# Start-up reordered: loads interleaved, tile 0's graph layer peeled out of the loops and run ahead of the query/key fold, exp moved one step later

A Trainium2 kernel in raw Bass, reviewed for correctness before it was run.

## The reference

~~~python
import numpy as np
import jax
import jax.numpy as jnp
def _softmax(x, axis=-1):
    return jax.nn.softmax(x, axis=axis)
def _gelu(x):
    return jax.nn.gelu(x, approximate=True)
def _silu(x):
    return jax.nn.silu(x)
def _sigmoid(x):
    return jax.nn.sigmoid(x)
def _layernorm(x, axis=-1, eps=1e-05):
    m = jnp.mean(x, axis=axis, keepdims=True)
    v = jnp.var(x, axis=axis, keepdims=True)
    return (x - m) / jnp.sqrt(v + eps)
def _scatter_add(tgt, idx, src, axis=0):
    return tgt.at[idx].add(src)
def _segment_sum(src, seg, n):
    return jax.ops.segment_sum(src, seg, n)
kernel_name = 'mk_adj_ffn_d1_adj_r2_a2baca'
def setup_inputs(seed: int=0):
    np.random.seed(seed)
    _w = jnp.asarray
    def _rec_inputs():
        import jax
        import jax.numpy as jnp
        _gk = jax.random.key(seed)
        x = -0.0002928 + 1 * jax.random.normal(jax.random.fold_in(_gk, 1), (3327, 256), jnp.float32)
        _a = jax.random.bernoulli(jax.random.fold_in(_gk, 2), 0.00240457, (3327, 3327))
        adj = _a.astype(jnp.int32)
        return (x, adj)
    x, adj = _rec_inputs()
    def _L0_gnn_setup():
        import jax, jax.numpy as jnp
        import numpy as np
        N, D_IN, D_OUT = (4096, 256, 256)
        key = jax.random.key(seed)
        ks = jax.random.split(key, 8)
        scale_in = 1.0 / np.sqrt(D_IN)
        scale_cat = 1.0 / np.sqrt(2 * D_OUT)
        return {'x': jax.random.normal(ks[0], (N, D_IN), dtype=jnp.float32), 'adj': jax.random.randint(ks[1], (N, N), 0, 2, dtype=jnp.int32), 'W_self': jax.random.uniform(ks[2], (D_IN, D_OUT), jnp.float32, -scale_in, scale_in), 'b_self': jax.random.uniform(ks[3], (D_OUT,), jnp.float32, -scale_in, scale_in), 'W_nb': jax.random.uniform(ks[4], (D_IN, D_OUT), jnp.float32, -scale_in, scale_in), 'b_nb': jax.random.uniform(ks[5], (D_OUT,), jnp.float32, -scale_in, scale_in), 'W_comb': jax.random.uniform(ks[6], (2 * D_OUT, D_OUT), jnp.float32, -scale_cat, scale_cat), 'b_comb': jax.random.uniform(ks[7], (D_OUT,), jnp.float32, -scale_cat, scale_cat)}
    _L0_gnn_all = _L0_gnn_setup()
    _L0_gnn_in = {k: v for k, v in _L0_gnn_all.items() if k in ('W_self', 'b_self', 'W_nb', 'b_nb', 'W_comb', 'b_comb')}
    del _L0_gnn_all
    def _L0_ffn_setup():
        import jax, jax.numpy as jnp
        import numpy as np
        N_DIM = 256
        HEADS = 8
        NUM_EXPERTS = 32768
        NUM_KEYS = 128
        DIM_KEY = 128
        TOPK = 16
        SCALE = 0.02
        key = jax.random.key(seed)
        k0, k1, k2, k3, k4 = jax.random.split(key, 5)
        x = jax.random.normal(k0, (1, 1024, N_DIM), dtype=jnp.float32)
        W_q = jax.random.normal(k1, (N_DIM, 2 * HEADS * DIM_KEY), dtype=jnp.float32) * SCALE
        keys = jax.random.normal(k2, (HEADS, NUM_KEYS, 2, DIM_KEY), dtype=jnp.float32) * SCALE
        down_embed = jax.random.normal(k3, (NUM_EXPERTS, N_DIM), dtype=jnp.float32) * SCALE
        up_embed = jax.random.normal(k4, (NUM_EXPERTS, N_DIM), dtype=jnp.float32) * SCALE
        return {'x': x, 'W_q': W_q, 'keys': keys, 'down_embed': down_embed, 'up_embed': up_embed}
    _L0_ffn_all = _L0_ffn_setup()
    _L0_ffn_in = {k: v for k, v in _L0_ffn_all.items() if k in ('W_q', 'keys', 'down_embed', 'up_embed')}
    del _L0_ffn_all
    return {'x': x, 'adj': adj, 'L0_gnn_W_self': _L0_gnn_in['W_self'], 'L0_gnn_b_self': _L0_gnn_in['b_self'], 'L0_gnn_W_nb': _L0_gnn_in['W_nb'], 'L0_gnn_b_nb': _L0_gnn_in['b_nb'], 'L0_gnn_W_comb': _L0_gnn_in['W_comb'], 'L0_gnn_b_comb': _L0_gnn_in['b_comb'], 'L0_ffn_W_q': _L0_ffn_in['W_q'], 'L0_ffn_keys': _L0_ffn_in['keys'], 'L0_ffn_down_embed': _L0_ffn_in['down_embed'], 'L0_ffn_up_embed': _L0_ffn_in['up_embed']}
def reference(x, adj, L0_gnn_W_self, L0_gnn_b_self, L0_gnn_W_nb, L0_gnn_b_nb, L0_gnn_W_comb, L0_gnn_b_comb, L0_ffn_W_q, L0_ffn_keys, L0_ffn_down_embed, L0_ffn_up_embed):
    import jax
    import jax.numpy as jnp
    def _L0_gnn_ref(x, adj, W_self, b_self, W_nb, b_nb, W_comb, b_comb):
        import jax, jax.numpy as jnp
        import numpy as np
        N, D_IN, D_OUT = (4096, 256, 256)
        mask = (adj > 0).astype(x.dtype)
        deg = jnp.sum(mask, axis=1, keepdims=True)
        agg = mask @ x / jnp.maximum(deg, 1.0)
        self_f = x @ W_self + b_self
        nb_f = agg @ W_nb + b_nb
        combined = jnp.concatenate([self_f, nb_f], axis=-1)
        out = combined @ W_comb + b_comb
        return jax.nn.relu(out)
    def _L0_ffn_ref(x, W_q, keys, down_embed, up_embed):
        import jax, jax.numpy as jnp
        import numpy as np
        N_DIM = 256
        HEADS = 8
        NUM_EXPERTS = 32768
        NUM_KEYS = 128
        DIM_KEY = 128
        TOPK = 16
        SCALE = 0.02
        b, n, d = x.shape
        q = (x @ W_q).reshape(b, n, 2, HEADS, DIM_KEY).transpose(2, 0, 1, 3, 4)
        sim = jnp.einsum('pbnhd,hkpd->pbnhk', q, keys)
        sx, ix = jax.lax.top_k(sim[0], TOPK)
        sy, iy = jax.lax.top_k(sim[1], TOPK)
        all_scores = (sx[..., :, None] + sy[..., None, :]).reshape(b, n, HEADS, TOPK * TOPK)
        scores, pk_idx = jax.lax.top_k(all_scores, TOPK)
        w_down = down_embed[pk_idx]
        w_up = up_embed[pk_idx]
        h = jnp.einsum('bnd,bnhkd->bnhk', x, w_down)
        h = jax.nn.gelu(h, approximate=False)
        h = jax.nn.softmax(scores, axis=-1) * h
        return jnp.einsum('bnhk,bnhkd->bnd', h, w_up)
    x = x + _L0_gnn_ref(_layernorm(x, axis=-1), adj, L0_gnn_W_self, L0_gnn_b_self, L0_gnn_W_nb, L0_gnn_b_nb, L0_gnn_W_comb, L0_gnn_b_comb)
    x = x + _L0_ffn_ref(_layernorm(x, axis=-1)[None], L0_ffn_W_q, L0_ffn_keys, L0_ffn_down_embed, L0_ffn_up_embed)[0]
    return x
_drawn_inputs = setup_inputs
def setup_inputs(seed=0):
    import zlib
    import numpy as np
    out = dict(_drawn_inputs(seed))
    spreads = {}
    factors = {'L0_gnn_b_self': 6.226,
     'L0_gnn_b_nb': 5.268,
     'L0_gnn_b_comb': 3.171,
     'L0_ffn_W_q': 8.0,
     'L0_ffn_keys': 8.0,
     'L0_ffn_down_embed': 8.0,
     'L0_ffn_up_embed': 8.0}
    for name, (base, spread) in spreads.items():
        noise = np.random.default_rng([zlib.crc32(name.encode()), seed]).standard_normal(out[name].shape)
        drawn = base * np.exp(spread * noise) if base else spread * noise
        out[name] = jnp.asarray(drawn.astype(out[name].dtype))
    for name, factor in factors.items():
        out[name] = (out[name] * factor).astype(out[name].dtype)
    return out
~~~

## The kernel before

This version passed the check below.

~~~python
from contextlib import ExitStack
import numpy as np
import concourse.bass as bass
from concourse import mybir
from concourse.alu_op_type import AluOpType as ALU
ACT = mybir.ActivationFunctionType
AX = mybir.AxisListType
F32, F16, BF16, I32 = mybir.dt.float32, mybir.dt.float16, mybir.dt.bfloat16, mybir.dt.int32
P = 128
D = 256
KD = D // P
HEADS, KEYS, TOPK = 8, 128, 16
EPS = 1e-5
UP = 2048.0
TAKEN = -(2.0 ** 127)
RECTS = [(0, 1, 16), (1, 1, 8), (2, 2, 5), (4, 4, 3), (8, 8, 1)]
SLOTS = [(i0 + a) * TOPK + b for i0, ni, nj in RECTS for a in range(ni) for b in range(nj)]
S = len(SLOTS)
assert all(i * TOPK + j in SLOTS for i in range(TOPK) for j in range(TOPK) if (i + 1) * (j + 1) <= TOPK)
def graph_and_experts(nc, x, adj_t, wself_t, wnb_t, wcomb, bcols, bcomb, wq_t, keys_t, down_t, up, out):
    N = x.shape[0]
    T = (N + P - 1) // P
    LAST = N - (T - 1) * P
    CA = 20
    PH = 2 * HEADS
    assert T % 2 == 0
    GROUPS = [(T * g // 4, T * (g + 1) // 4) for g in range(4)]
    with ExitStack() as ctx:
        def sb(name, shape, dt=F32):
            return ctx.enter_context(nc.sbuf_tensor(name, shape, dt))
        def psum(name, shape, dt=F32):
            return ctx.enter_context(nc.psum_tensor(name, shape, dt))
        def sem(name):
            return ctx.enter_context(nc.semaphore(name))
        xs = sb("xs", [P, T, D])
        hi = sb("hi", [P, T, D + 2], F16)
        lo = sb("lo", [P, T, D], F16)
        x1 = sb("x1", [P, T, D])
        wsim = sb("wsim", [P, KD, PH * KEYS])
        wab = sb("wab", [P, 4, D])
        cpart = sb("cpart", [1, 3, D], BF16)
        cbias = sb("cbias", [3, D], BF16)
        up_rows = sb("up_rows", [3, P], BF16)
        down_sb = sb("down_sb", [P, KD, S])
        up_sb = sb("up_sb", [S, D])
        ident = sb("ident", [P, P])
        neg_half = sb("neg_half", [P, T])
        eps = sb("eps", [P, T])
        minus_one = sb("minus_one", [P, 1])
        gelu_all = sb("gelu_all", [P, T, S])
        wn_in = sb("wn_in", [P, KD, D])
        b_in = sb("b_in", [P, 4])
        bc_in = sb("bc_in", [1, D])
        x1_flat = x1[:].rearrange("p t d -> p (t d)")
        wq_in = x1_flat[:, 0:PH * D].rearrange("p (q d) -> p q d", q=PH)
        keys_in = x1_flat[:, PH * D:PH * (D + KEYS)].rearrange("p (q k) -> p q k", q=PH)
        ws_in = x1_flat[:, PH * (D + KEYS):PH * (D + KEYS) + KD * D].rearrange("p (k d) -> p k d", k=KD)
        wc_in = gelu_all[:].rearrange("p t s -> p (t s)")[:, 0:4 * D].rearrange("p (k d) -> p k d", k=4)
        st6 = sb("st6", [P, T, 6])
        mv = sb("mv", [P, T, 2])
        rs0 = sb("rs0", [P, T])
        rs1 = sb("rs1", [P, T])
        rs2 = sb("rs2", [P, T])
        raw = sb("raw", [P, 2, T, P], I32)
        inv = sb("inv", [P, CA, P], BF16)
        mask = sb("mask", [P, 2, T, P], F16)
        deg1 = sb("deg1", [P, 2])
        rdeg = sb("rdeg", [P, 2])
        aggn = sb("aggn", [P, D])
        xs_cur = sb("xs_cur", [P, 2, D])
        x_cur = sb("x_cur", [P, 2, D])
        lhs4 = sb("lhs4", [P, 4, P])
        r1 = sb("r1", [P, D])
        st6b = sb("st6b", [P, 6])
        mvb = sb("mvb", [P, 2])
        veps = sb("veps", [P, 1])
        rstd = sb("rstd", [P, 1])
        x2 = sb("x2", [P, D])
        x2t = sb("x2t", [P, KD, P])
        sim_sb = sb("sim_sb", [P, 2, PH, KEYS])
        cvec = sim_sb[0:1, 0, 0:6].rearrange("p (n a) k -> p n (a k)", n=3)
        hpair = sb("hpair", [P, 2, S])
        rest = sb("rest", [P, 4, KEYS])
        s16 = sb("s16", [P, 2, 2, HEADS, TOPK])
        cand = sb("cand", [P, 2, HEADS, S])
        top = sb("top", [P, HEADS, TOPK])
        drop = sb("drop", [P, HEADS, TOPK])
        e16 = sb("e16", [P, HEADS, TOPK])
        taken = sb("taken", [P, HEADS, S])
        rem1 = sb("rem1", [P, HEADS, S])
        rem2 = sb("rem2", [P, HEADS, S])
        below = sb("below", [P, HEADS, S])
        e1 = sb("e1", [P, HEADS, S])
        sel = sb("sel", [P, HEADS, S])
        zsum = sb("zsum", [P, HEADS])
        zrec = sb("zrec", [P, HEADS])
        prob = sb("prob", [P, HEADS, S])
        half4, half2 = sel[:, 0:4], sel[:, 4:6]
        coef = sb("coef", [P, S])
        w = sb("w", [P, S])
        wt = sb("wt", [S, P])
        up_keep = sb("up_keep", [P, D])
        out_sb = sb("out_sb", [P, 2, D])
        agg_ps = [psum(f"agg_ps{b}", [P, 512]) for b in range(2)]
        tp_ps = psum("tp_ps", [P, 4, P])
        ob_bank = psum("ob_bank", [P, 512])
        ob_ps = ob_bank[:, 0:D]
        sim_ps = [psum(f"sim_ps{b}", [P, 4, KEYS]) for b in range(2)]
        tp2_ps = psum("tp2_ps", [P, 512])
        up_ps = psum("up_ps", [P, 512])
        h_ps, wt_ps = tp2_ps[:, D:D + S], up_ps[0:S, D:D + P]
        x_in = [sem(f"x_in{g}") for g in range(len(GROUPS))]
        fold_in, small_in, expert_in = sem("fold_in"), sem("small_in"), sem("expert_in")
        filled, ident_ready, zeroed = sem("filled"), sem("ident_ready"), sem("zeroed")
        stat_steps, stats_x, rstd_x = sem("stat_steps"), sem("stats_x"), sem("rstd_x")
        scale_x, xs_ready, hi_ready, lo_ready = sem("scale_x"), sem("xs_ready"), sem("hi_ready"), sem("lo_ready")
        lo_last = sem("lo_last")
        folded, fold_kept, cvec_ready, bias_in = sem("folded"), sem("fold_kept"), sem("cvec_ready"), sem("bias_in")
        raw_loaded, xs_loaded, x_loaded, stored = (
            [sem(f"{n}_{e}") for e in ("even", "odd")] for n in ("raw_loaded", "xs_loaded", "x_loaded", "stored"))
        inv_ready, mask_act, mask_rest = sem("inv_ready"), sem("mask_act"), sem("mask_rest")
        agg_done, deg_step, rdeg_ready, aggn_ready = sem("agg_done"), sem("deg_step"), sem("rdeg_ready"), sem("aggn_ready")
        tp_done, lhs_ready, ob_done, r1_ready, x1_ready = (
            sem("tp_done"), sem("lhs_ready"), sem("ob_done"), sem("r1_ready"), sem("x1_ready"))
        st_step, mv_ready, veps_step, rstd_ready, x2_ready = (
            sem("st_step"), sem("mv_ready"), sem("veps_step"), sem("rstd_ready"), sem("x2_ready"))
        tp2_done, x2t_ready, sim_done, sim_ready, h_done, h_ready, gelu_ready = (
            sem("tp2_done"), sem("x2t_ready"), sem("sim_done"), sem("sim_ready"), sem("h_done"), sem("h_ready"),
            sem("gelu_ready"))
        ranked, cand_ready, below_ready, e1_ready, top_ready, drop_ready, e16_ready, taken_ready, z_step, zrec_ready = (
            sem("ranked"), sem("cand_ready"), sem("below_ready"), sem("e1_ready"), sem("top_ready"),
            sem("drop_ready"), sem("e16_ready"), sem("taken_ready"), sem("z_step"), sem("zrec_ready"))
        up_kept = sem("up_kept")
        steps = [sem("steps_even"), sem("steps_odd")]
        pool_step, w_ready, wt_done, wt_ready, up_done, out_ready = (
            sem("pool_step"), sem("w_ready"), sem("wt_done"), sem("wt_ready"), sem("up_done"), sem("out_ready"))
        apart_dve, apart_act, apart_pool, apart_pe = sem("apart_dve"), sem("apart_act"), sem("apart_pool"), sem("apart_pe")
        def wait_apart(eng, s, value, own):
            eng.wait_ge(s, value)
            eng.sem_inc(own, 1)
        def tiles_loop(eng, first, last, offsets, step):
            lo_i = 2 - min(offsets) + (-min(offsets)) % 2
            n2 = (T - 1 - max(offsets) - lo_i + 1) // 2
            for i in range(first, lo_i):
                step(i, i % 2, lambda off, i=i: 0 <= i + off < T)
            with eng.Fori(lo_i // 2, lo_i // 2 + n2) as pair:
                step(pair * 2, 0, lambda off: True)
                step(pair * 2 + 1, 1, lambda off: True)
            for i in range(lo_i + 2 * n2, last + 1):
                step(i, i % 2, lambda off, i=i: 0 <= i + off < T)
        def loads(t, b):
            return 8 * (t - b) + 16
        def at_least(eng, s, value):
            if type(value) is not int or value > 0:
                eng.wait_ge(s, value)
        block = ctx.enter_context(nc.Block())
        @block.sync
        def _(sp):
            for g, (t0, t1) in enumerate(GROUPS[:-1]):
                sp.dma_start(xs[:, t0:t1, :], x[t0 * P:t1 * P, :].rearrange("(t p) d -> p t d", p=P)).then_inc(x_in[g], 16)
            t0 = GROUPS[-1][0]
            sp.dma_start(xs[:, t0:T - 1, :],
                         x[t0 * P:(T - 1) * P, :].rearrange("(t p) d -> p t d", p=P)).then_inc(x_in[-1], 16)
            sp.wait_ge(zeroed, 1)
            sp.dma_start(xs[0:LAST, T - 1, :], x[(T - 1) * P:N, :]).then_inc(x_in[-1], 16)
            def load_small():
                sp.dma_start(wc_in, wcomb.rearrange("(c p) d -> p c d", p=P)).then_inc(small_in, 16)
                sp.dma_start(wn_in[:], wnb_t.rearrange("(c p) d -> p c d", p=P)).then_inc(small_in, 16)
                sp.dma_start(ws_in, wself_t.rearrange("(c p) d -> p c d", p=P)).then_inc(small_in, 16)
                sp.dma_start(b_in[:], bcols).then_inc(small_in, 16)
                sp.dma_start(bc_in[:], bcomb).then_inc(small_in, 16)
            def spread_bias():
                sp.wait_ge(cvec_ready, 6)
                sp.dma_start(cbias[:], cpart[:]).then_inc(bias_in, 16)
            def load_raw(t, b):
                at_least(sp, inv_ready, t - 1)
                at_least(sp, mask_rest, t - 1)
                sp.dma_start(raw[:, b], adj_t[bass.ds(t, 1)].rearrange("o p c i -> (o p) c i")).then_inc(raw_loaded[b], 16)
            def load_cur(t, b):
                if type(t) is int and t == 0:
                    sp.wait_ge(xs_ready, T)
                at_least(sp, tp_done, t - 1)
                at_least(sp, x1_ready, t - 1)
                sp.dma_start(xs_cur[:, b], xs[:, bass.ds(t, 1), :].rearrange("p o d -> p (o d)")).then_inc(xs_loaded[b], 16)
                rows = LAST if type(t) is int and t == T - 1 else P
                sp.dma_start(x_cur[0:rows, b], x[bass.ds(t * P, rows), :]).then_inc(x_loaded[b], 16)
            def store(t, b):
                sp.wait_ge(out_ready, t + 1)
                rows = LAST if type(t) is int and t == T - 1 else P
                sp.dma_start(out[bass.ds(t * P, rows), :], out_sb[0:rows, b]).then_inc(stored[b], 16)
            def step(i, b, live):
                if live(5):
                    load_raw(i + 5, 1 - b)
                if type(i) is int and i == -5:
                    load_small()
                    sp.dma_start(wq_in, wq_t).then_inc(fold_in, 16)
                    sp.dma_start(keys_in, keys_t).then_inc(fold_in, 16)
                    sp.dma_start(down_sb[:], down_t.rearrange("(c p) s -> p c s", p=P)).then_inc(expert_in, 16)
                    sp.dma_start(up_sb[:], up).then_inc(expert_in, 16)
                if type(i) is int and i == -4:
                    spread_bias()
                if live(3):
                    load_cur(i + 3, 1 - b)
                if live(-4):
                    store(i - 4, b)
            tiles_loop(sp, -5, T + 3, (-4, 5), step)
            for b in range(2):
                sp.wait_ge(stored[b], 8 * T)
        @block.gpsimd
        def _(pool):
            pool.memset(ident[:], 0.0).then_inc(filled, 1)
            pool.memset(neg_half[:], -0.5).then_inc(filled, 1)
            pool.memset(eps[:], EPS).then_inc(filled, 1)
            pool.memset(up_rows[:], UP).then_inc(filled, 1)
            pool.memset(hi[:, :, D:D + 2], 1.0).then_inc(filled, 1)
            pool.memset(x_cur[:], 0.0).then_inc(filled, 1)
            pool.wait_ge(filled, 6)
            pool.affine_select(out=ident[:], in_=ident[:], compare_op=ALU.not_equal, fill=1.0, base=0,
                               pattern=[[-1, P]], channel_multiplier=1).then_inc(ident_ready, 1)
            def rstd_of_x(g):
                r = slice(*GROUPS[g])
                pool.wait_ge(stats_x, GROUPS[g][1])
                pool.tensor_tensor(rs0[:, r], mv[:, r, 1], eps[:, r], ALU.add).then_inc(rstd_x, 1)
                pool.wait_ge(rstd_x, 2 * g + 1)
                pool.tensor_tensor(rs1[:, r], rs0[:, r], neg_half[:, r], ALU.pow).then_inc(rstd_x, 1)
            def low_of_x(g):
                r = slice(*GROUPS[g])
                pool.wait_ge(hi_ready, g + 1)
                pool.tensor_tensor(lo[:, r], xs[:, r], hi[:, r, 0:D], ALU.subtract).then_inc(lo_ready, 1)
            def pairs(t, b):
                wait_apart(pool, ranked, 4 * t + 4, apart_pool)
                slot = 0
                for i0, ni, nj in RECTS:
                    o = cand[:, b, :, slot:slot + ni * nj].rearrange("p h (i j) -> p h i j", j=nj)
                    sx = s16[:, b, 0, :, i0:i0 + ni].rearrange("p h (i o) -> p h i o", o=1)
                    sy = s16[:, b, 1, :, 0:nj].rearrange("p h (o j) -> p h o j", o=1)
                    last = pool.tensor_tensor(o, sx.to_broadcast([P, HEADS, ni, nj]),
                                              sy.to_broadcast([P, HEADS, ni, nj]), ALU.add)
                    slot += ni * nj
                last.then_inc(cand_ready, 1)
            def fall(t, b):
                at_least(pool, e1_ready, t)
                wait_apart(pool, cand_ready, t + 1, apart_pool)
                pool.tensor_tensor(below[:], cand[:, b], cand[:, b, :, 0:1].to_broadcast([P, HEADS, S]),
                                   ALU.subtract).then_inc(below_ready, 1)
            def fall_top(t):
                at_least(pool, e16_ready, t)
                wait_apart(pool, top_ready, t + 1, apart_pool)
                pool.tensor_tensor(drop[:], top[:], top[:, :, 0:1].to_broadcast([P, HEADS, TOPK]),
                                   ALU.subtract).then_inc(drop_ready, 1)
            def weigh(t):
                def chain(n):
                    wait_apart(pool, pool_step, 5 * t + n, apart_pool)
                pool.wait_ge(e1_ready, t + 1)
                wait_apart(pool, taken_ready, t + 1, apart_pool)
                pool.tensor_tensor(sel[:], e1[:], taken[:], ALU.mult).then_inc(pool_step, 1)
                chain(1)
                wait_apart(pool, zrec_ready, t + 1, apart_pool)
                pool.tensor_tensor(prob[:], sel[:],
                                   zrec[:].rearrange("p (h o) -> p h o", o=1).to_broadcast([P, HEADS, S]),
                                   ALU.mult).then_inc(pool_step, 1)
            def sum_heads(t):
                def chain(n):
                    wait_apart(pool, pool_step, 5 * t + n, apart_pool)
                chain(2)
                pool.tensor_tensor(half4, prob[:, 0:4], prob[:, 4:8], ALU.add).then_inc(pool_step, 1)
                chain(3)
                pool.tensor_tensor(half2, half4[:, 0:2], half4[:, 2:4], ALU.add).then_inc(pool_step, 1)
                chain(4)
                pool.tensor_tensor(coef[:], half2[:, 0], half2[:, 1], ALU.add).then_inc(pool_step, 1)
                chain(5)
            def scale_by_gelu(t, b):
                at_least(pool, wt_done, t)
                wait_apart(pool, gelu_ready, t + 2 - b, apart_pool)
                pool.tensor_tensor(w[:], coef[:], gelu_all[:, bass.ds(t, 1), :].rearrange("p o s -> p (o s)"),
                                   ALU.mult).then_inc(w_ready, 1)
            def residual(t, b):
                wait_apart(pool, r1_ready, t + 1, apart_pool)
                wait_apart(pool, x_loaded[b], loads(t, b), apart_pool)
                pool.tensor_tensor(x1[:, bass.ds(t, 1), :].rearrange("p o d -> p (o d)"), r1[:], x_cur[:, b],
                                   ALU.add).then_inc(x1_ready, 1)
            def rstd_of(t):
                wait_apart(pool, mv_ready, t + 1, apart_pool)
                pool.tensor_tensor(veps[:], mvb[:, 1:2], eps[:, 0:1], ALU.add).then_inc(veps_step, 1)
                wait_apart(pool, veps_step, t + 1, apart_pool)
                pool.tensor_tensor(rstd[:], veps[:], neg_half[:, 0:1], ALU.pow).then_inc(rstd_ready, 1)
            def finish(t, b):
                if type(t) is not int or t > 1:
                    pool.wait_ge(stored[b], loads(t, b) - 16)
                wait_apart(pool, up_kept, t + 1, apart_pool)
                pool.tensor_tensor(out_sb[:, b], up_keep[:], x1[:, bass.ds(t, 1), :].rearrange("p o d -> p (o d)"),
                                   ALU.add).then_inc(out_ready, 1)
            def mask_part(t, b):
                wait_apart(pool, raw_loaded[b], loads(t, b), apart_pool)
                if type(t) is not int or t > 1:
                    wait_apart(pool, agg_done, t - 1, apart_pool)
                pool.tensor_scalar(mask[:, b, CA:T], raw[:, b, CA:T], 1.0, 0.0, ALU.min,
                                   ALU.max).then_inc(mask_rest, 1)
            def step(i, b, live):
                if live(-2):
                    fall_top(i - 2)
                if live(-1):
                    pairs(i - 1, 1 - b)
                if live(2):
                    residual(i + 2, b)
                if live(-2):
                    weigh(i - 2)
                if live(2):
                    rstd_of(i + 2)
                if live(-2):
                    sum_heads(i - 2)
                    scale_by_gelu(i - 2, b)
                if live(-3):
                    finish(i - 3, 1 - b)
                if live(-1):
                    fall(i - 1, 1 - b)
                if live(4):
                    mask_part(i + 4, b)
            rstd_of_x(0)
            rstd_of_x(1)
            low_of_x(0)
            rstd_of_x(2)
            low_of_x(1)
            rstd_of_x(3)
            low_of_x(2)
            tiles_loop(pool, -2, T + 2, (-3, 4), step)
        @block.scalar
        def _(act):
            def keep_wab():
                act.wait_ge(folded, 1)
                act.copy(wab[:, 0:2], tp_ps[:].rearrange("p (a b) k -> p a (b k)", a=2)).then_inc(fold_kept, 1)
                act.wait_ge(folded, 2)
                act.copy(wab[:, 2:4], tp2_ps[:].rearrange("p (a d) -> p a d", a=2)).then_inc(fold_kept, 1)
            def keep_wsim(n):
                act.wait_ge(folded, 4 + n)
                act.copy(wsim[:, n % 2, (n // 2) * 512:(n // 2 + 1) * 512],
                         sim_ps[n % 2][:].rearrange("p a k -> p (a k)")).then_inc(fold_kept, 1)
            def high_of_x(g):
                r = slice(*GROUPS[g])
                act.wait_ge(xs_ready, GROUPS[g][1])
                act.copy(hi[:, r, 0:D], xs[:, r]).then_inc(hi_ready, 1)
            def mask_inv(t, b):
                act.wait_ge(raw_loaded[b], loads(t, b))
                at_least(act, mask_act, t)
                act.activation(inv[:], raw[:, b, 0:CA], ACT.Relu, bias=1.0, scale=-1.0).then_inc(inv_ready, 1)
            def mask_of(t, b):
                act.wait_ge(inv_ready, t + 1)
                at_least(act, agg_done, t - 1)
                act.activation(mask[:, b, 0:CA], inv[:], ACT.Relu, bias=1.0, scale=-1.0).then_inc(mask_act, 1)
            def mean(t, b):
                act.wait_ge(rdeg_ready, t + 1)
                act.activation(aggn[:], agg_ps[b][:, 0:D], ACT.Copy, scale=rdeg[:, b:b + 1]).then_inc(aggn_ready, 1)
            def keep_lhs(t):
                act.wait_ge(tp_done, t + 1)
                act.copy(lhs4[:], tp_ps[:]).then_inc(lhs_ready, 1)
            def relu(t):
                act.wait_ge(ob_done, t + 1)
                at_least(act, x1_ready, t)
                act.activation(r1[:], ob_ps, ACT.Relu, scale=1.0 / UP).then_inc(r1_ready, 1)
            def keep_x2t(t):
                act.wait_ge(tp2_done, t + 1)
                act.copy(x2t[:].rearrange("p k n -> p (k n)"), tp2_ps[:, 0:D]).then_inc(x2t_ready, 1)
            def keep_sim(t, b, g):
                act.wait_ge(sim_done, 4 * t + g + 1)
                at_least(act, ranked, 4 * t - 4)
                act.copy(sim_sb[:, b, 4 * g:4 * g + 4], sim_ps[g % 2][:]).then_inc(sim_ready, 1)
            def keep_h(t, b):
                if b == 0:
                    at_least(act, gelu_ready, t)
                act.wait_ge(h_done, t + 1)
                act.copy(hpair[:, b], h_ps).then_inc(h_ready, 1)
            def gelu_two(t):
                wait_apart(act, h_ready, t + 2, apart_act)
                act.activation(gelu_all[:, bass.ds(t, 2), :], hpair[:], ACT.Gelu).then_inc(gelu_ready, 2)
            def exp(t):
                act.wait_ge(below_ready, t + 1)
                at_least(act, pool_step, 5 * t - 4)
                act.activation(e1[:], below[:], ACT.Exp).then_inc(e1_ready, 1)
            def exp_top(t):
                act.wait_ge(drop_ready, t + 1)
                at_least(act, z_step, t)
                act.activation(e16[:], drop[:], ACT.Exp).then_inc(e16_ready, 1)
            def mark(t):
                act.wait_ge(top_ready, t + 1)
                at_least(act, pool_step, 5 * t - 4)
                act.activation(taken[:], rem2[:], ACT.Relu, bias=minus_one[:], scale=2.0 / TAKEN).then_inc(taken_ready, 1)
            def keep_up(t):
                act.wait_ge(up_done, t + 1)
                at_least(act, out_ready, t)
                act.copy(up_keep[:], up_ps[:, 0:D]).then_inc(up_kept, 1)
            def keep_wt(t):
                act.wait_ge(wt_done, t + 1)
                act.copy(wt[:], wt_ps).then_inc(wt_ready, 1)
            def step(i, b, live):
                if live(-2):
                    exp_top(i - 2)
                if live(2):
                    mean(i + 2, b)
                if live(1):
                    keep_sim(i + 1, 1 - b, 0)
                if live(2):
                    keep_lhs(i + 2)
                if live(-3):
                    keep_up(i - 3)
                if live(-2):
                    mark(i - 2)
                if live(1):
                    keep_sim(i + 1, 1 - b, 1)
                if b and live(0):
                    gelu_two(i - 1)
                if live(2):
                    relu(i + 2)
                if live(1):
                    keep_sim(i + 1, 1 - b, 2)
                    keep_sim(i + 1, 1 - b, 3)
                    keep_h(i + 1, 1 - b)
                if type(i) is int and i == -2:
                    for n in range(4, 8):
                        keep_wsim(n)
                masking = live(4)
                if masking:
                    mask_inv(i + 4, b)
                if live(2):
                    keep_x2t(i + 2)
                if masking:
                    mask_of(i + 4, b)
                if live(-2):
                    keep_wt(i - 2)
                if live(-1):
                    exp(i - 1)
            high_of_x(0)
            high_of_x(1)
            mask_inv(0, 0)
            mask_of(0, 0)
            high_of_x(2)
            high_of_x(3)
            keep_wab()
            mask_inv(1, 1)
            mask_of(1, 1)
            for n in range(4):
                keep_wsim(n)
            tiles_loop(act, -2, T + 2, (-3, 4), step)
        @block.vector
        def _(dve):
            dve.memset(xs[:, T - 1, :], 0.0).then_inc(zeroed, 1)
            dve.memset(minus_one[:], -1.0).then_inc(zeroed, 1)
            def stats_of_x(g):
                t0, t1 = GROUPS[g]
                dve.wait_ge(x_in[g], 32 if t1 == T else 16)
                for t in range(t0, t1):
                    dve.bn_stats(st6[:, t], xs[:, t]).then_inc(stat_steps, 1)
                for t in range(t0, t1):
                    dve.wait_ge(stat_steps, t + 1)
                    dve.bn_aggr(mv[:, t], st6[:, t]).then_inc(stats_x, 1)
            def normalise_x(g):
                t0, t1 = GROUPS[g]
                dve.wait_ge(rstd_x, 2 * g + 2)
                dve.tensor_scalar(rs2[:, t0:t1], rs1[:, t0:t1], UP, None, ALU.mult).then_inc(scale_x, 1)
                dve.wait_ge(scale_x, g + 1)
                for t in range(t0, t1):
                    dve.tensor_scalar(xs[:, t], xs[:, t], mv[:, t, 0:1], rs2[:, t:t + 1], ALU.subtract,
                                      ALU.mult).then_inc(xs_ready, 1)
            stats_of_x(0)
            stats_of_x(1)
            normalise_x(0)
            stats_of_x(2)
            normalise_x(1)
            stats_of_x(3)
            for t in range(2):
                dve.wait_ge(raw_loaded[t], 16)
                dve.tensor_scalar(mask[:, t, CA:T], raw[:, t, CA:T], 1.0, 0.0, ALU.min, ALU.max).then_inc(mask_rest, 1)
                normalise_x(2 + t)
            dve.wait_ge(folded, 3)
            dve.wait_ge(small_in, 80)
            dve.tensor_tensor(cvec[:, 0], up_ps[0:1, 0:D], bc_in[:], ALU.add).then_inc(cvec_ready, 1)
            for n in range(3):
                dve.wait_ge(cvec_ready, 2 * n + 1)
                dve.tensor_copy(cpart[:, n], cvec[:, n]).then_inc(cvec_ready, 1)
                if n < 2:
                    dve.wait_ge(cvec_ready, 2 * n + 2)
                    dve.tensor_tensor(cvec[:, n + 1], cvec[:, n], cpart[:, n], ALU.subtract).then_inc(cvec_ready, 1)
            r = slice(*GROUPS[3])
            dve.wait_ge(hi_ready, 4)
            dve.tensor_tensor(lo[:, r], xs[:, r], hi[:, r, 0:D], ALU.subtract).then_inc(lo_last, 1)
            def degree(t, b):
                dve.wait_ge(agg_done, t + 1)
                dve.tensor_scalar(deg1[:, b:b + 1], agg_ps[b][:, D:D + 1], 1.0, None, ALU.max).then_inc(deg_step, 1)
                dve.wait_ge(deg_step, t + 1)
                dve.reciprocal(rdeg[:, b:b + 1], deg1[:, b:b + 1]).then_inc(rdeg_ready, 1)
            count = [0, 0]
            def signal(ins, b):
                count[b] += 1
                ins.then_inc(steps[b], 1)
                return count[b]
            def rank(t, b, sb_, g):
                wait_apart(dve, sim_ready, 4 * t + g + 1, apart_dve)
                if type(t) is not int or t > 1:
                    wait_apart(dve, cand_ready, t - 1, apart_dve)
                rows = range(4 * g, 4 * g + 4)
                best = [s16[:, b, q // HEADS, q % HEADS] for q in rows]
                done = [signal(dve.max(best[k][:, 0:8], sim_sb[:, b, q]), sb_) for k, q in enumerate(rows)]
                for k, q in enumerate(rows):
                    dve.wait_ge(steps[sb_], done[k])
                    done[k] = signal(dve.match_replace(rest[:, k], best[k][:, 0:8], sim_sb[:, b, q], TAKEN), sb_)
                for k in range(4):
                    dve.wait_ge(steps[sb_], done[k])
                    last = dve.max(best[k][:, 8:16], rest[:, k])
                    if k < 3:
                        signal(last, sb_)
                last.then_inc(ranked, 1)
            def take(t, b, sb_, h0):
                hs = range(h0, h0 + 4)
                if h0 == 0:
                    wait_apart(dve, cand_ready, t + 1, apart_dve)
                    if type(t) is not int or t > 0:
                        wait_apart(dve, drop_ready, t, apart_dve)
                        wait_apart(dve, taken_ready, t, apart_dve)
                n = {h: signal(dve.max(top[:, h, 0:8], cand[:, b, h]), sb_) for h in hs}
                for h in hs:
                    dve.wait_ge(steps[sb_], n[h])
                    n[h] = signal(dve.match_replace(rem1[:, h], top[:, h, 0:8], cand[:, b, h], TAKEN), sb_)
                for h in hs:
                    dve.wait_ge(steps[sb_], n[h])
                    n[h] = signal(dve.max(top[:, h, 8:16], rem1[:, h]), sb_)
                for h in hs:
                    dve.wait_ge(steps[sb_], n[h])
                    last = dve.match_replace(rem2[:, h], top[:, h, 8:16], rem1[:, h], TAKEN)
                    if h < HEADS - 1:
                        signal(last, sb_)
                if h0 + 4 == HEADS:
                    last.then_inc(top_ready, 1)
            def norm(t):
                dve.wait_ge(e16_ready, t + 1)
                dve.tensor_reduce(zsum[:], e16[:], AX.X, ALU.add).then_inc(z_step, 1)
                dve.wait_ge(z_step, t + 1)
                at_least(dve, pool_step, 5 * t - 3)
                dve.reciprocal(zrec[:], zsum[:]).then_inc(zrec_ready, 1)
            def stats(t):
                wait_apart(dve, x1_ready, t + 1, apart_dve)
                dve.bn_stats(st6b[:], x1[:, bass.ds(t, 1), :].rearrange("p o d -> p (o d)")).then_inc(st_step, 1)
                wait_apart(dve, st_step, t + 1, apart_dve)
                dve.bn_aggr(mvb[:], st6b[:]).then_inc(mv_ready, 1)
            def normalise(t):
                dve.wait_ge(rstd_ready, t + 1)
                at_least(dve, tp2_done, t)
                dve.tensor_scalar(x2[:], x1[:, bass.ds(t, 1), :].rearrange("p o d -> p (o d)"), mvb[:, 0:1], rstd[:],
                                  ALU.subtract, ALU.mult).then_inc(x2_ready, 1)
            def step(i, b, live):
                if count[1 - b]:
                    dve.wait_ge(steps[1 - b], count[1 - b])
                    dve.sem_clear(steps[1 - b])
                count[1 - b] = 0
                count[b] = 0
                if live(2):
                    degree(i + 2, b)
                if live(0):
                    rank(i, b, b, 0)
                if live(-2):
                    norm(i - 2)
                if live(0):
                    rank(i, b, b, 1)
                    rank(i, b, b, 2)
                if live(2):
                    stats(i + 2)
                if live(0):
                    rank(i, b, b, 3)
                if live(2):
                    normalise(i + 2)
                if live(-1):
                    take(i - 1, 1 - b, b, 0)
                    take(i - 1, 1 - b, b, 4)
            tiles_loop(dve, -2, T + 1, (-2, 2), step)
        @block.tensor
        def _(pe):
            pe.wait_ge(small_in, 80)
            for dst, src, c0 in ((tp_ps[:].rearrange("p (a b) k -> p a (b k)", a=2), wn_in, 2),
                                 (tp2_ps[:].rearrange("p (a d) -> p a d", a=2), ws_in, 0)):
                for m in range(KD):
                    for k in range(KD):
                        mm = pe.matmul(dst[:, m], src[:, k, m * P:(m + 1) * P], wc_in[:, c0 + k], start=(k == 0),
                                       stop=(k == KD - 1))
                mm.then_inc(folded, 1)
            for c in range(4):
                mm = pe.matmul(up_ps[0:1, 0:D], b_in[:, c:c + 1], wc_in[:, c], start=(c == 0), stop=(c == 3))
            mm.then_inc(folded, 1)
            def fold_sim(n):
                if n == 0:
                    pe.wait_ge(fold_in, 32)
                if n > 1:
                    pe.wait_ge(fold_kept, n + 1)
                for a in range(4):
                    q = 4 * (n // 2) + a
                    mm = pe.matmul(sim_ps[n % 2][:, a], wq_in[:, q, (n % 2) * P:(n % 2 + 1) * P], keys_in[:, q],
                                   start=True, stop=True)
                mm.then_inc(folded, 1)
            def aggregate(t, b, c0, c1):
                if c0 == 0:
                    pe.wait_ge(mask_act, t + 1)
                    pe.wait_ge(mask_rest, t + 1)
                    at_least(pe, aggn_ready, t - 1)
                for c in range(c0, c1):
                    if type(t) is int and t == 0:
                        for g in range(len(GROUPS)):
                            if c == GROUPS[g][0]:
                                pe.wait_ge(hi_ready, g + 1)
                                if g < 3:
                                    pe.wait_ge(lo_ready, g + 1)
                                else:
                                    pe.wait_ge(lo_last, 1)
                    if c > 0:
                        pe.matmul(agg_ps[b][:, 0:D], mask[:, b, c], lo[:, c], start=False, stop=False)
                    mm = pe.matmul(agg_ps[b][:, 0:D + 1], mask[:, b, c], hi[:, c, 0:D + 1], start=(c == 0),
                                   stop=(c == T - 1))
                    if c == 0:
                        pe.matmul(agg_ps[b][:, 0:D], mask[:, b, c], lo[:, c], start=False, stop=False)
                return mm
            def turn(t, b):
                pe.wait_ge(aggn_ready, t + 1)
                pe.wait_ge(xs_loaded[b], loads(t, b))
                at_least(pe, lhs_ready, t)
                for k in range(KD):
                    pe.transpose(tp_ps[:, k], aggn[:, k * P:(k + 1) * P], ident[:])
                for k in range(KD):
                    mm = pe.transpose(tp_ps[:, KD + k], xs_cur[:, b, k * P:(k + 1) * P], ident[:])
                mm.then_inc(tp_done, 1)
            def combine(t):
                pe.wait_ge(lhs_ready, t + 1)
                at_least(pe, r1_ready, t)
                pe.matmul(ob_ps, up_rows[:], cbias[:], start=True, stop=False)
                for q in range(4):
                    mm = pe.matmul(ob_ps, lhs4[:, q], wab[:, q], start=False, stop=(q == 3))
                mm.then_inc(ob_done, 1)
            def turn_x2(t):
                pe.wait_ge(x2_ready, t + 1)
                at_least(pe, h_ready, t)
                for k in range(KD):
                    mm = pe.transpose(tp2_ps[:, k * P:(k + 1) * P], x2[:, k * P:(k + 1) * P], ident[:])
                mm.then_inc(tp2_done, 1)
            def similar(t, gs):
                if 0 in gs:
                    pe.wait_ge(x2t_ready, t + 1)
                if type(t) is int and t == 0:
                    pe.wait_ge(fold_kept, 10)
                for g in gs:
                    at_least(pe, sim_ready, 4 * t + g - 1)
                    for k in range(KD):
                        mm = pe.matmul(sim_ps[g % 2][:].rearrange("p a k -> p (a k)"), x2t[:, k],
                                       wsim[:, k, g * 512:(g + 1) * 512], start=(k == 0), stop=(k == KD - 1))
                    mm.then_inc(sim_done, 1)
            def descend(t):
                for k in range(KD):
                    mm = pe.matmul(h_ps, x2t[:, k], down_sb[:, k], start=(k == 0), stop=(k == KD - 1))
                mm.then_inc(h_done, 1)
            def turn_w(t):
                at_least(pe, out_ready, t)
                wait_apart(pe, w_ready, t + 1, apart_pe)
                pe.transpose(wt_ps, w[:], ident[:]).then_inc(wt_done, 1)
            def ascend(t):
                pe.wait_ge(wt_ready, t + 1)
                pe.matmul(up_ps[:, 0:D], wt[:], up_sb[:], start=True, stop=True).then_inc(up_done, 1)
            def step(i, b, live):
                if live(1):
                    similar(i + 1, (0,))
                if live(2):
                    turn(i + 2, b)
                if live(-3):
                    ascend(i - 3)
                if live(1):
                    similar(i + 1, (1,))
                if live(2):
                    combine(i + 2)
                if live(1):
                    similar(i + 1, (2, 3))
                    descend(i + 1)
                if type(i) is int and i == -2:
                    for n in range(4, 8):
                        fold_sim(n)
                if live(3):
                    aggregate(i + 3, 1 - b, 0, 13)
                if live(2):
                    turn_x2(i + 2)
                if live(3):
                    aggregate(i + 3, 1 - b, 13, T).then_inc(agg_done, 1)
                if live(-2):
                    turn_w(i - 2)
            pe.wait_ge(ident_ready, 1)
            aggregate(0, 0, 0, GROUPS[3][0])
            for n in range(4):
                fold_sim(n)
            aggregate(0, 0, GROUPS[3][0], T).then_inc(agg_done, 1)
            pe.wait_ge(fold_kept, 2)
            pe.wait_ge(bias_in, 16)
            pe.wait_ge(expert_in, 32)
            tiles_loop(pe, -2, T + 2, (-3, 3), step)
def kernel(x, adj, L0_gnn_W_self, L0_gnn_b_self, L0_gnn_W_nb, L0_gnn_b_nb, L0_gnn_W_comb, L0_gnn_b_comb,
           L0_ffn_W_q, L0_ffn_keys, L0_ffn_down_embed, L0_ffn_up_embed):
    import numpy as _np
    import concourse.bacc as _bacc
    from concourse import mybir as _mybir
    from concourse.bass_utils import run_bass_kernel_spmd as _run
    x, adj = _np.asarray(x), _np.asarray(adj)
    n = x.shape[0]
    tiles = -(-n // P)
    square = _np.zeros((tiles * P, tiles * P), adj.dtype)
    square[:n, :n] = adj
    adj_t = square.reshape(tiles, P, tiles, P).transpose(0, 3, 2, 1)
    wq_t = _np.asarray(L0_ffn_W_q).T.reshape(2 * HEADS, P, D).transpose(1, 0, 2)
    keys_t = _np.asarray(L0_ffn_keys).transpose(3, 2, 0, 1).reshape(P, 2 * HEADS, KEYS)
    b_self, b_nb = _np.asarray(L0_gnn_b_self), _np.asarray(L0_gnn_b_nb)
    bcols = _np.concatenate([b_self, b_nb]).reshape(4, P).T
    given = {
        "x": x,
        "adj_t": adj_t,
        "wself_t": _np.asarray(L0_gnn_W_self).T,
        "wnb_t": _np.asarray(L0_gnn_W_nb).T,
        "wcomb": _np.asarray(L0_gnn_W_comb),
        "bcols": bcols,
        "bcomb": _np.asarray(L0_gnn_b_comb).reshape(1, D),
        "wq_t": wq_t,
        "keys_t": keys_t,
        "down_t": _np.asarray(L0_ffn_down_embed)[SLOTS].T,
        "up": _np.asarray(L0_ffn_up_embed)[SLOTS],
    }
    nc = _bacc.Bacc("TRN2", target_bir_lowering=False, num_devices=1)
    arrays, args = {}, []
    for name, a in given.items():
        a = _np.ascontiguousarray(a)
        arrays[f"in_{name}"] = a
        args.append(nc.dram_tensor(f"in_{name}", a.shape, _mybir.dt.from_np(a.dtype), kind="ExternalInput").ap())
    out = nc.dram_tensor("out_x", (n, D), _mybir.dt.float32, kind="ExternalOutput").ap()
    graph_and_experts(nc, *args, out)
    r = _run(nc, [arrays], core_ids=[0])
    return r.results[0]["out_x"]
~~~

## The change

The change shortens the start of the kernel. Small weights are loaded between the groups of `x`, and tile 0's transposes, combine and relu are peeled out of the loops so that they run inside tile 1's aggregation. The query/key weight fold comes after that work, with `turn_x2(0)` placed between its two halves so that TensorE stays busy while tile 0 is normalised. In the steady loop, ScalarE runs `mean` first and takes `exp` two steps behind, beside `exp_top`.

~~~diff
--- before.py
+++ after.py
@@ -155,15 +155,18 @@
                 eng.wait_ge(s, value)
         block = ctx.enter_context(nc.Block())
         @block.sync
         def _(sp):
-            for g, (t0, t1) in enumerate(GROUPS[:-1]):
-                sp.dma_start(xs[:, t0:t1, :], x[t0 * P:t1 * P, :].rearrange("(t p) d -> p t d", p=P)).then_inc(x_in[g], 16)
-            t0 = GROUPS[-1][0]
-            sp.dma_start(xs[:, t0:T - 1, :],
-                         x[t0 * P:(T - 1) * P, :].rearrange("(t p) d -> p t d", p=P)).then_inc(x_in[-1], 16)
-            sp.wait_ge(zeroed, 1)
-            sp.dma_start(xs[0:LAST, T - 1, :], x[(T - 1) * P:N, :]).then_inc(x_in[-1], 16)
+            def load_x(g):
+                t0, t1 = GROUPS[g]
+                if t1 < T:
+                    sp.dma_start(xs[:, t0:t1, :],
+                                 x[t0 * P:t1 * P, :].rearrange("(t p) d -> p t d", p=P)).then_inc(x_in[g], 16)
+                    return
+                sp.dma_start(xs[:, t0:T - 1, :],
+                             x[t0 * P:(T - 1) * P, :].rearrange("(t p) d -> p t d", p=P)).then_inc(x_in[g], 16)
+                sp.wait_ge(zeroed, 1)
+                sp.dma_start(xs[0:LAST, T - 1, :], x[(T - 1) * P:N, :]).then_inc(x_in[g], 16)
             def load_small():
                 sp.dma_start(wc_in, wcomb.rearrange("(c p) d -> p c d", p=P)).then_inc(small_in, 16)
                 sp.dma_start(wn_in[:], wnb_t.rearrange("(c p) d -> p c d", p=P)).then_inc(small_in, 16)
                 sp.dma_start(ws_in, wself_t.rearrange("(c p) d -> p c d", p=P)).then_inc(small_in, 16)
@@ -190,21 +193,26 @@
                 sp.dma_start(out[bass.ds(t * P, rows), :], out_sb[0:rows, b]).then_inc(stored[b], 16)
             def step(i, b, live):
                 if live(5):
                     load_raw(i + 5, 1 - b)
-                if type(i) is int and i == -5:
-                    load_small()
-                    sp.dma_start(wq_in, wq_t).then_inc(fold_in, 16)
-                    sp.dma_start(keys_in, keys_t).then_inc(fold_in, 16)
-                    sp.dma_start(down_sb[:], down_t.rearrange("(c p) s -> p c s", p=P)).then_inc(expert_in, 16)
-                    sp.dma_start(up_sb[:], up).then_inc(expert_in, 16)
-                if type(i) is int and i == -4:
-                    spread_bias()
-                if live(3):
+                if live(3) and not (type(i) is int and i == -3):
                     load_cur(i + 3, 1 - b)
                 if live(-4):
                     store(i - 4, b)
-            tiles_loop(sp, -5, T + 3, (-4, 5), step)
+            load_x(0)
+            load_x(1)
+            load_small()
+            load_x(2)
+            load_x(3)
+            load_raw(0, 0)
+            load_raw(1, 1)
+            sp.dma_start(wq_in, wq_t).then_inc(fold_in, 16)
+            sp.dma_start(keys_in, keys_t).then_inc(fold_in, 16)
+            sp.dma_start(down_sb[:], down_t.rearrange("(c p) s -> p c s", p=P)).then_inc(expert_in, 16)
+            sp.dma_start(up_sb[:], up).then_inc(expert_in, 16)
+            spread_bias()
+            load_cur(0, 0)
+            tiles_loop(sp, -3, T + 3, (-4, 5), step)
             for b in range(2):
                 sp.wait_ge(stored[b], 8 * T)
         @block.gpsimd
         def _(pool):
@@ -391,12 +399,13 @@
             def keep_wt(t):
                 act.wait_ge(wt_done, t + 1)
                 act.copy(wt[:], wt_ps).then_inc(wt_ready, 1)
             def step(i, b, live):
+                if live(2):
+                    mean(i + 2, b)
                 if live(-2):
                     exp_top(i - 2)
-                if live(2):
-                    mean(i + 2, b)
+                    exp(i - 2)
                 if live(1):
                     keep_sim(i + 1, 1 - b, 0)
                 if live(2):
                     keep_lhs(i + 2)
@@ -413,11 +422,8 @@
                 if live(1):
                     keep_sim(i + 1, 1 - b, 2)
                     keep_sim(i + 1, 1 - b, 3)
                     keep_h(i + 1, 1 - b)
-                if type(i) is int and i == -2:
-                    for n in range(4, 8):
-                        keep_wsim(n)
                 masking = live(4)
                 if masking:
                     mask_inv(i + 4, b)
                 if live(2):
@@ -425,26 +431,33 @@
                 if masking:
                     mask_of(i + 4, b)
                 if live(-2):
                     keep_wt(i - 2)
-                if live(-1):
-                    exp(i - 1)
             high_of_x(0)
+            keep_wab()
             high_of_x(1)
             mask_inv(0, 0)
             mask_of(0, 0)
             high_of_x(2)
             high_of_x(3)
-            keep_wab()
             mask_inv(1, 1)
             mask_of(1, 1)
-            for n in range(4):
+            mean(0, 0)
+            keep_lhs(0)
+            relu(0)
+            for n in range(PH // 2):
                 keep_wsim(n)
-            tiles_loop(act, -2, T + 2, (-3, 4), step)
+            keep_x2t(0)
+            mask_inv(2, 0)
+            mask_of(2, 0)
+            tiles_loop(act, -1, T + 2, (-3, 4), step)
         @block.vector
         def _(dve):
             dve.memset(xs[:, T - 1, :], 0.0).then_inc(zeroed, 1)
             dve.memset(minus_one[:], -1.0).then_inc(zeroed, 1)
+            def mask_part(t):
+                dve.wait_ge(raw_loaded[t], 16)
+                dve.tensor_scalar(mask[:, t, CA:T], raw[:, t, CA:T], 1.0, 0.0, ALU.min, ALU.max).then_inc(mask_rest, 1)
             def stats_of_x(g):
                 t0, t1 = GROUPS[g]
                 dve.wait_ge(x_in[g], 32 if t1 == T else 16)
                 for t in range(t0, t1):
@@ -465,12 +478,15 @@
             normalise_x(0)
             stats_of_x(2)
             normalise_x(1)
             stats_of_x(3)
-            for t in range(2):
-                dve.wait_ge(raw_loaded[t], 16)
-                dve.tensor_scalar(mask[:, t, CA:T], raw[:, t, CA:T], 1.0, 0.0, ALU.min, ALU.max).then_inc(mask_rest, 1)
-                normalise_x(2 + t)
+            normalise_x(2)
+            mask_part(0)
+            normalise_x(3)
+            r = slice(*GROUPS[3])
+            dve.wait_ge(hi_ready, 4)
+            dve.tensor_tensor(lo[:, r], xs[:, r], hi[:, r, 0:D], ALU.subtract).then_inc(lo_last, 1)
+            mask_part(1)
             dve.wait_ge(folded, 3)
             dve.wait_ge(small_in, 80)
             dve.tensor_tensor(cvec[:, 0], up_ps[0:1, 0:D], bc_in[:], ALU.add).then_inc(cvec_ready, 1)
             for n in range(3):
@@ -478,11 +494,8 @@
                 dve.tensor_copy(cpart[:, n], cvec[:, n]).then_inc(cvec_ready, 1)
                 if n < 2:
                     dve.wait_ge(cvec_ready, 2 * n + 2)
                     dve.tensor_tensor(cvec[:, n + 1], cvec[:, n], cpart[:, n], ALU.subtract).then_inc(cvec_ready, 1)
-            r = slice(*GROUPS[3])
-            dve.wait_ge(hi_ready, 4)
-            dve.tensor_tensor(lo[:, r], xs[:, r], hi[:, r, 0:D], ALU.subtract).then_inc(lo_last, 1)
             def degree(t, b):
                 dve.wait_ge(agg_done, t + 1)
                 dve.tensor_scalar(deg1[:, b:b + 1], agg_ps[b][:, D:D + 1], 1.0, None, ALU.max).then_inc(deg_step, 1)
                 dve.wait_ge(deg_step, t + 1)
@@ -671,11 +684,8 @@
                     combine(i + 2)
                 if live(1):
                     similar(i + 1, (2, 3))
                     descend(i + 1)
-                if type(i) is int and i == -2:
-                    for n in range(4, 8):
-                        fold_sim(n)
                 if live(3):
                     aggregate(i + 3, 1 - b, 0, 13)
                 if live(2):
                     turn_x2(i + 2)
@@ -683,16 +693,23 @@
                     aggregate(i + 3, 1 - b, 13, T).then_inc(agg_done, 1)
                 if live(-2):
                     turn_w(i - 2)
             pe.wait_ge(ident_ready, 1)
-            aggregate(0, 0, 0, GROUPS[3][0])
+            aggregate(0, 0, 0, T).then_inc(agg_done, 1)
+            aggregate(1, 1, 0, 9)
+            pe.wait_ge(fold_kept, 2)
+            turn(0, 0)
+            aggregate(1, 1, 9, 18)
+            pe.wait_ge(bias_in, 16)
+            combine(0)
+            aggregate(1, 1, 18, T).then_inc(agg_done, 1)
             for n in range(4):
                 fold_sim(n)
-            aggregate(0, 0, GROUPS[3][0], T).then_inc(agg_done, 1)
-            pe.wait_ge(fold_kept, 2)
-            pe.wait_ge(bias_in, 16)
+            turn_x2(0)
+            for n in range(4, 8):
+                fold_sim(n)
             pe.wait_ge(expert_in, 32)
-            tiles_loop(pe, -2, T + 2, (-3, 3), step)
+            tiles_loop(pe, -1, T + 2, (-3, 3), step)
 def kernel(x, adj, L0_gnn_W_self, L0_gnn_b_self, L0_gnn_W_nb, L0_gnn_b_nb, L0_gnn_W_comb, L0_gnn_b_comb,
            L0_ffn_W_q, L0_ffn_keys, L0_ffn_down_embed, L0_ffn_up_embed):
     import numpy as _np
     import concourse.bacc as _bacc
~~~

## The check

The check is the build for the chip, then a run in the instruction-level simulator with its race detector on. The run must end, and the outputs must be finite and agree with the reference within bounds. The ways it can end:

A. it passes
B. a data race: two accesses to the same memory (SBUF, PSUM or DRAM) that nothing orders, a PSUM bank conflict among them
C. a semaphore race: a wait that different increments can meet, or an increment or clear that is not ordered with a wait and can change what the wait sees
D. deadlock or hang: instructions wait on each other for ever, whether the build finds the cycle, the simulator stops, or the run times out
E. NaN or inf turns up in an output or on the way
F. wrong values: finite, but they differ from the reference by more than the check allows
G. a read of memory that was never written or still holds another tile's data, or an access out of bounds
H. the build refuses the kernel: no space, an operand or instruction that the hardware rules do not allow, or a check of the builder such as low-precision accumulation
I. the chip stops the program with an error

## The review, before the run

With N = 3327: T = 26, LAST = 127, and GROUPS is (0,6), (6,13), (13,19), (19,26).

**Shared storage, the riskiest area.** `x1_flat` has 26·256 = 6656 columns, and the fold inputs fill all of them. `wq_in` takes 0:4096 (x1 tiles 0..15), `keys_in` takes 4096:6144 (tiles 16..23), and `ws_in` takes 6144:6656 (tiles 24, 25). Block q of `wq_in` is therefore exactly `x1[:, q]`.

`residual(0)` on Pool writes `x1[:, 0]`, which is `wq_in[:, 0]`. `fold_sim(0)` and `fold_sim(1)` on PE read that block, since q = 4*(n//2)+a gives q = 0..3.

- Before: PE ran `fold_sim(0..3)` ahead of its loop, so they preceded `combine(0)`. The chain `ob_done` → `relu(0)` → `r1_ready` → `residual(0)` put the write after the reads. `fold_sim(4..7)` came after `combine(0)`, but it reads only q = 8..15 and so misses `x1[:, 0]`.
- After: PE runs `combine(0)`, then `aggregate(1, 1, 18, T)`, then `fold_sim(0)`. `residual(0)` waits only for `r1_ready` ≥ 1 and `x_loaded[0]` ≥ 16. The first follows from `combine(0)`, and the second from a DMA that does not depend on PE's fold. `fold_sim(0)` waits only for `fold_in` ≥ 32. PE's first wait that implies `residual(0)` is `x2_ready` in `turn_x2(0)`, after `fold_sim(3)`.

Nothing orders the Pool write with the PE reads. Engines run independent streams joined by semaphores (the Trainium skill, "Trainium Architecture — The Big Picture"), so PE's program order cannot hold Pool back.

By timing, one relu and one Pool add must finish while PE issues 16 aggregation matmuls. Pool probably overwrites query block 0 before PE reads it, so the values would be wrong as well. `residual(1)` is safe: `combine(1)` follows every fold.

**Start-up waits.**
- `folded` reaches 3, then 4+n. `fold_kept` reaches 2, then 3+n. `fold_sim(n)` waits n+1, and `similar(0)` waits 10. These agree.
- `keep_wab` before `high_of_x(1)` needs only `small_in` = 80, and those loads wait for nothing.
- `turn(0, 0)` needs `mean(0, 0)`, which needs `degree(0)` in the DVE loop. DVE's prologue needs `hi_ready` 4, `raw_loaded` and `folded` 3, all reachable.
- `spread_bias` waits for `cvec_ready` 6, which PE's tile 0 work does not block. `load_cur(0, 0)` follows with `xs_ready` 26.
- ACT's `keep_wsim(4)` waits for PE past `turn_x2(0)`. That needs `relu(0)`, already issued, plus Pool, DVE and SP's `load_cur(0, 0)`. No cycle.

**`mask_rest` has two writers.** Pool's third increment follows `residual(0)`, hence `combine(0)`, `bias_in`, `cvec_ready` 6, and DVE's `mask_part(1)`. The waits for 2 are unambiguous.

**SP loop.** Peeled `load_raw(0, 0)`, `load_raw(1, 1)` and `load_cur(0, 0)` match the old steps. The loop resumes with `load_raw(2, 0)`, and the guard skips the duplicate `load_cur`. `raw_loaded[0]` is 16, then 32, matching `loads`.

**PE and ACT loops from -1.** Step -2's work is all peeled: `aggregate(1)`, `turn(0)`, `combine(0)`, `turn_x2(0)`, and on ACT `mean`, `keep_lhs`, `relu`, `keep_x2t` and mask 2. Each is done once.

**exp at i-2.** `exp(t)` needs `below_ready` t+1 from Pool step t+1, one step earlier. `pool_step` ≥ 5t-4 protects `e1`. All 26 tiles are covered, with no cycle.

**PSUM.** `turn(0, 0)` and `turn_x2(0)` reuse `tp_ps` and `tp2_ps` after `fold_kept` ≥ 2. `sim_ps` is guarded by `fold_kept`. The two aggregations use separate banks.

**Other aliases.** `cvec` in `sim_sb` is finished before `combine(0)`. `wc_in` in `gelu_all` is read before any gelu. Shapes and dtypes are unchanged.

The place that deserves least trust is `combine(0)` standing ahead of `fold_sim(0)` while `x1` still holds `wq_in`.

A 3%, B 90%, C 1%, D 2%, E 0.5%, F 2.5%, G 0.5%, H 0.3%, I 0.2%
Forecast: B

## The result

The version failed with a data race.

~~~text
RaceCondition: Single-core race (core 0)
WRITE(x1) without proper synchronization with prior op READ(x1) which is PE instruction #126, but this WRITE is only synchronized with PE instructions through #109.
Prior Instruction I-3468 :  PE Matmult wait:S[fold_in]>=32 out=[dt.float32@sim_ps0_set:[[512, 128], [1, 128]]] in=[dt.float32@x1_set+4096:[[6656, 128], [1, 128]], dt.float32@x1_set:[[6656, 128], [1, 128]]] start_tensor_calc=True stop_tensor_calc=True tile_size=(128, 128) tile_position=(0, 0) 
Current Instruction I-297 :  PL TensorTensor out=[dt.float32@x1_set:[[6656, 128], [1, 256]]] in=[dt.float32@r1_set:[[256, 128], [1, 256]], dt.float32@x_cur_set:[[512, 128], [1, 256]]] op=AluOpType.add  update:S[x1_ready]++1
~~~

## The repair

A later version passed the same check. Against the failing version:

~~~diff
--- before.py
+++ after.py
@@ -52,9 +52,9 @@
         b_in = sb("b_in", [P, 4])
         bc_in = sb("bc_in", [1, D])
         x1_flat = x1[:].rearrange("p t d -> p (t d)")
-        wq_in = x1_flat[:, 0:PH * D].rearrange("p (q d) -> p q d", q=PH)
-        keys_in = x1_flat[:, PH * D:PH * (D + KEYS)].rearrange("p (q k) -> p q k", q=PH)
-        ws_in = x1_flat[:, PH * (D + KEYS):PH * (D + KEYS) + KD * D].rearrange("p (k d) -> p k d", k=KD)
+        ws_in = x1_flat[:, 0:KD * D].rearrange("p (k d) -> p k d", k=KD)
+        wq_in = x1_flat[:, KD * D:(KD + PH) * D].rearrange("p (q d) -> p q d", q=PH)
+        keys_in = x1_flat[:, (KD + PH) * D:(KD + PH) * D + PH * KEYS].rearrange("p (q k) -> p q k", q=PH)
         wc_in = gelu_all[:].rearrange("p t s -> p (t s)")[:, 0:4 * D].rearrange("p (k d) -> p k d", k=4)
         st6 = sb("st6", [P, T, 6])
         mv = sb("mv", [P, T, 2])
~~~

## Why

`wq_in` has no memory of its own; it lies over `x1`. In the failing version `wq_in = x1_flat[:, 0:PH * D]` starts at column 0, so query block 0 is the same bytes as `x1[:, 0]`. The changed PE prologue puts `combine(0)` and `aggregate(1, 1, 18, T)` ahead of `fold_sim(n)`.

After `combine(0)`, `ob_done` releases `relu(0)` on ScalarE. `relu(0)` raises `r1_ready`, and `residual(0)` on Pool then writes `x1[:, 0]`. `residual(0)` waits only for `r1_ready` and `x_loaded[0]`. `fold_sim(0)` waits only for `fold_in`. No path leads from the fold's reads to the Pool write.

The tool's numbers match a count of PE's matmuls and transposes in program order:

- weight and bias folds, 8 + 4: #1 to #12
- `aggregate(0, 0, 0, T)`, 26 chunks of two: #13 to #64
- `aggregate(1, 1, 0, 9)`: #65 to #82
- `turn(0, 0)`: #83 to #86
- `aggregate(1, 1, 9, 18)`: #87 to #104
- `combine(0)`, 1 + 4: #105 to #109
- `aggregate(1, 1, 18, T)`, 8 chunks of two: #110 to #125
- first matmul of `fold_sim(0)`: #126

The write is "only synchronized with PE instructions through #109", which is the last matmul of `combine(0)`. The read is #126, with `wait:S[fold_in]>=32` and operands at `x1_set+4096` (`keys_in` block 0) and at `x1_set` (`wq_in` block 0). The Pool instruction writes 256 columns from `x1_set`, which is `x1[:, 0]`. The first matmul of `fold_sim(1)`, #130, reads the other half of block 0 and is equally unordered.

The version before had the order twice. PE ran `fold_sim(0..3)` before its loop, where `combine(0)` stood. ScalarE ran `keep_wsim(n)` for those four, each waiting on `folded`, before its loop, where `relu(0)` stood. The change moved both `combine(0)` and `relu(0)` in front.

The repair keeps the new schedule and changes the layout. `ws_in` now takes x1 tiles 0 and 1, `wq_in` tiles 2 to 17, and `keys_in` tiles 18 to 25. The total is still 512 + 4096 + 2048 = 6656 columns.

- `residual(0)` now overwrites `ws_in`. Its readers are #5 to #8, well inside "through #109".
- `residual(1)` overwrites the rest of `ws_in`. It follows `combine(1)`, in PE's first loop step, after all eight folds.
- `residual(2)` is the first write to a `wq_in` block. It follows `combine(2)`, one PE step later still.

This is a cure: the reads now precede the write along a chain of semaphores. All three changed lines belong to it, since moving `ws_in` to the front shifts the other two.

The DMA that fills `ws_in` is awaited by PE's first wait, `small_in` at 80.

The interleaved loads, `exp` at `i - 2`, the earlier `keep_wab()` and the DVE reordering have nothing to do with this fault. The repair leaves them as they are, and that version passes.

The evidence does not settle whether any value came out wrong. The message lists the read as prior and the write as current, so at least #126 was handled before the write in that run.

## On a chip

The missing order is real on a chip too: engines run independent streams and only semaphores tie them, as the Trainium skill's "Trainium Architecture — The Big Picture" states. If Pool's write lands before #126 or #130 reads, query block 0 folds wrongly into `wsim`, nothing in the kernel checks for it, and every tile's first similarity block is wrong. Whether that timing occurs is not run; it rests on the skill page and the code.

## The review in hindsight

The review named the fault and the letter. The deciding step was to work out the alias in tiles ("Block q of `wq_in` is therefore exactly `x1[:, q]`") and then to ask what orders `residual(0)` with `fold_sim(0)`. It found that PE's first wait implying that write is in `turn_x2(0)`, after `fold_sim(3)`.

One sentence goes too far: "Pool probably overwrites query block 0 before PE reads it, so the values would be wrong as well." The sentence before it counts the work on each side but gives no durations, and the tool lists PE #126 as the prior access and the Pool write as the current one. The race needed no such guess.

The review also credits the old order to PE's program order alone. ScalarE held it a second time, because `keep_wsim(0..3)` came before `relu(0)`. Had `relu(0)` alone stayed behind `keep_wsim(0..3)`, that guard would have remained; moving `combine(0)` without `mean(0, 0)` and `keep_lhs(0)` would instead have hung, since it waits for `lhs_ready`.

## What to carry to other kernels

When work is pulled forward past a set-up phase, list every buffer whose set-up contents share bytes with a buffer the moved work leads to writing, and work out the overlap in the units of the writer, here x1 tiles. For each overlap, follow the semaphores from the last read of the old contents to the first write of the new; program order on the reader's engine counts only if the signal that releases the writer comes after the read. When the schedule is to stay, placing the contents that are read first where the first overwrite falls can restore the order without a new semaphore, as this repair did.
